# A change to a kernel

A Trainium2 kernel in raw Bass. Each change is traced through the code before it is run; then its result is given, and at the end why.

## The inputs

From the reference program:

~~~python
kernel_name = 'mk_gnn_preln_d1_gnn_r16_673c24'
~~~

The reference program's inputs, by name, type and shape:

~~~text
x: float32 [1024, 512]
src: int32 [16384]
dst: int32 [16384]
L0_gnn_cond: float32 [16, 256, 512]
L0_gnn_bn_w: float32 [512]
L0_gnn_bn_b: float32 [512]
L0_gnn_gcn_in_w: float32 [512, 512]
L0_gnn_gcn_in_b: float32 [512]
L0_gnn_gcn_out_w: float32 [512, 512]
L0_gnn_gcn_out_b: float32 [512]
L0_gnn_Wq: float32 [4, 512, 512]
L0_gnn_Wk: float32 [4, 512, 512]
L0_gnn_Wv: float32 [4, 512, 512]
L0_gnn_Wo: float32 [4, 512, 512]
L0_gnn_ln2_w: float32 [4, 512]
L0_gnn_ln2_b: float32 [4, 512]
L0_gnn_ln3_w: float32 [4, 512]
L0_gnn_ln3_b: float32 [4, 512]
L0_gnn_geglu_w: float32 [4, 512, 4096]
L0_gnn_geglu_b: float32 [4, 4096]
L0_gnn_ffo_w: float32 [4, 2048, 512]
L0_gnn_ffo_b: float32 [4, 512]
~~~

## The kernel

This version passes the check below. Parts that the changes do not touch are left out, as marked.

~~~python
import concourse.bass as bass
from concourse import mybir
from contextlib import ExitStack
def gnn_preln_kernel(
    nc: bass.Bass,
    x: bass.AP,
    src: bass.AP,
    dst: bass.AP,
    condT: bass.AP,
    pieces: bass.AP,
    cols: bass.AP,
    rows: bass.AP,
    out: bass.AP,
):
    f32 = mybir.dt.float32
    f32r = mybir.dt.float32r
    f16 = mybir.dt.float16
    i32 = mybir.dt.int32
    i16 = mybir.dt.int16
    ALU = mybir.AluOpType
    ACT = mybir.ActivationFunctionType
    AX = mybir.AxisListType
    P = 128
    N, D = x.shape
    NT, KC = N // P, D // P
    GROUPS = condT.shape[0]
    M = condT.shape[3] // 2
    PAIRS = 4
    E = src.shape[0] * src.shape[1]
    CHUNKS = E // P
    HALF = N // 2
    L = (pieces.shape[0] - 10) // 32
    UNITS = GROUPS * PAIRS
    MG = 8
    PIECES = 4 * MG
    FIRST_PIECES = 10
    COL = {"bn_w": 0, "bn_b": 4, "ln2_w": 8, "ln2_b": 24, "ln3_w": 40, "ln3_b": 56, "geglu_b": 72}
    EPS = 1e-5
    FLUSHES = 3
    FLUSH = (CHUNKS + NT - 1) // FLUSHES
    SLOTS = CHUNKS + NT
    RING = 8
    HEAVY, PICKS = 1024.0, 32
    G_FIRST, G_STEP = 15, 14
    DIGIT, MID_LOW, MID_HIGH = 5776.0, 2880.0, 2880.0
    SHIFT, MINUS = 545.0, -238.5
    ROUND = 1.5 * 2.0 ** 23
    Q_SCALE = 0.125
    assert NT == GROUPS and L * 32 == 128 and FLUSH * FLUSHES == CHUNKS + NT - 1 and CHUNKS == P
    assert MID_LOW == MID_HIGH
    assert (E + N) * (1 + 2.0 ** -8) < HEAVY * (PICKS - 1)
    assert P * SHIFT * MINUS == -(MID_LOW + DIGIT * MID_HIGH) and FLUSH * P + 1 <= 2 * MID_LOW + 1
    assert (FLUSH * P + 1) * DIGIT - DIGIT * MID_HIGH - MID_LOW < 2.0 ** 24 and MID_LOW + DIGIT * MID_HIGH < 2.0 ** 24
    with ExitStack() as ctx:
        def sb(name, shape, dt, where=ctx):
            return where.enter_context(nc.sbuf_tensor(name, shape, dt))
        def sem(name):
            return ctx.enter_context(nc.semaphore(name))
        stage = sb("stage", [P, 2, 1024], f32)
        oT_hi = sb("oT_hi", [P, PAIRS, P], f32r)
        oT_lo = sb("oT_lo", [P, PAIRS, P], f32r)
        o_full = sb("o_full", [P, PAIRS, P], f32)
        full = sb("full", [P, 2, D], f32)
        bias_row = sb("bias_row", [P, D], f32)
        cols_sb = sb("cols_sb", [P, cols.shape[1]], f32)
        ident = sb("ident", [P, P], f32)
        mhalf = sb("mhalf", [P, NT], f32)
        stats = sb("stats", [P, 2, 6], f32)
        mv = sb("mv", [P, 2], f32)
        veps = sb("veps", [P, 1], f32)
        rstd = sb("rstd", [P, 1], f32)
        nmx = sb("nmx", [P, 2], f32)
        rsum = sb("rsum", [P, 2], f32)
        rinv = sb("rinv", [P, 2], f32)
        deg = sb("deg", [P, NT], f32)
        dinv = sb("dinv", [P, NT], f32)
        bn = sb("bn", [P, 8], f32)
        x_stats = sb("x_stats", [P, NT, 6], f32)
        x_mv = sb("x_mv", [P, NT, 2], f32)
        x_veps = sb("x_veps", [P, NT], f32)
        x_rstd = sb("x_rstd", [P, NT], f32)
# ... lines 82 to 105 left out
        (h,), (oh_s, oh_d, iota0, iota1, shift, minus, before, ones16, ind, ge, per_col, need_row), (_, raw0) = overlay(
            [("h", [P, NT, D], f32)],
            [("oh_s", [P, RING, P], f16), ("oh_d", [P, RING, HALF], f16), ("iota0", [P, SLOTS + 1], f16),
             ("iota1", [P, HALF], f16), ("shift", [P, HALF], f16), ("minus", [P, P], f16),
             ("before", [P, P], f16), ("ones16", [P, P], f16), ("ind", [P, NT, P], f16),
             ("ge", [P, SLOTS], f16), ("per_col", [P, NT], f16), ("need_row", [P, P], f16)],
            [("over_h", [P, 2, 1024], f32), ("raw0", [P, 2, 1024], f32)])
        (w_hi,), (_, pick1, lo_c1, xs_c1), (_, dig_h, xs_a) = overlay(
            [("w_hi", [P, 4, KC, D], f32r)],
            [("over_w", [P, KC, D], f32), ("pick1", [P, NT, PICKS], f32r), ("lo_c1", [P, N], f32r),
             ("xs_c1", [P, D], f32r)],
            [("over_wq_hi", [P, KC, D], f32), ("dig_h", [P, NT, HALF], f32), ("xs_a", [P, NT // 2, D], f32)])
# ... lines 118 to 183 left out
        def z_end(t):
            if t < 4:
                return stage[:, t // 2, t % 2 * D:(t % 2 + 1) * D]
# ... lines 187 to 204 left out
        stage_in = [sem("stage_in0"), sem("stage_in1")]
# ... lines 206 to 213 left out
        strip_ok, a_acc = sem("strip_ok"), sem("a_acc")
# ... lines 215 to 227 left out
        a_digit, a_low, a_dec = sem("a_digit"), sem("a_low"), sem("a_dec")
        xs_lo_odd, agg_half = sem("xs_lo_odd"), sem("agg_half")
        deg_mm, deg_ok, dinv_ok = sem("deg_mm"), sem("deg_ok"), sem("dinv_ok")
        g_mm, xs_ok, xs_hi_ok, xs_lo_ok, agg_mm, gcn_ok = (
            sem("g_mm"), sem("xs_ok"), sem("xs_hi_ok"), sem("xs_lo_ok"), sem("agg_mm"), sem("gcn_ok"))
        hT_mm = sem("hT_mm")
        w_hi_ok, w_ok = sem("w_hi_ok"), sem("w_ok")
        k_mm, k_hi_ok, k_ok = sem("k_mm"), sem("k_hi_ok"), sem("k_ok")
        v_mm, v_hi_ok, v_ok = sem("v_mm"), sem("v_hi_ok"), sem("v_ok")
        s_mm, mx_ok, exp_ok, rinv_ok, pn_ok = (sem("s_mm"), sem("mx_ok"), sem("exp_ok"), sem("rinv_ok"),
                                               sem("pn_ok"))
        t_mm, pT_hi_ok, pT_ok, pv_mm = sem("t_mm"), sem("pT_hi_ok"), sem("pT_ok"), sem("pv_mm")
        z2_ok, t2_mm, full2_ok, x2_hi_ok, x2_ok = (sem("z2_ok"), sem("t2_mm"), sem("full2_ok"),
                                                   sem("x2_hi_ok"), sem("x2_ok"))
        q_mm, q_ok, qt_mm, qb_hi_ok, qb_ok, qb_zero = (sem("q_mm"), sem("q_ok"), sem("qt_mm"),
                                                       sem("qb_hi_ok"), sem("qb_ok"), sem("qb_zero"))
        o_part_ok = sem("o_part_ok")
        o_hi_ok, o_ok, wo_mm, h_att, z3_ok, h_bias = (sem("o_hi_ok"), sem("o_ok"), sem("wo_mm"),
                                                      sem("h_att"), sem("z3_ok"), sem("h_bias"))
        t3_mm, full3_ok, x3_hi_ok, x3_ok = sem("t3_mm"), sem("full3_ok"), sem("x3_hi_ok"), sem("x3_ok")
        u_mm, gel_ok, ff_ok, f_hi_ok, f_ok, ffo_mm, h_ffo = (
            sem("u_mm"), sem("gel_ok"), sem("ff_ok"), sem("f_hi_ok"), sem("f_ok"), sem("ffo_mm"),
            sem("h_ffo"))
        block = ctx.enter_context(nc.Block())
        def wait_apart(eng, on, value):
            eng.wait_ge(on, value)
            eng.sem_inc(waited, 1)
        def bits(ap):
            return ap.bitcast(f32)
        T3_BANK = [6, 6, 1, 1, 0, 0, 4, 5]
        def step_bank(j, a, s, v):
            return (6, 1)[v] if isinstance(j, int) and (j, a, s) == (0, 0, 0) else 2 * (s % 2) + v
        def attn_place(part, which, half):
            return (w_hi, w_lo)[part][:, which, 2 * half:2 * half + 2, :].rearrange("p k n -> p (k n)")
        def up_place(part, a, r):
            return (wg_hi, wg_lo)[part][:, a, 2 * r:2 * r + 2].rearrange("p k v n -> p (k v n)")
        def mlp_place(part, j, a, s):
            if s == 0:
                return (wf_hi, wf_lo)[part][:, a].rearrange("p c n -> p (c n)")
            if s == 3 or (isinstance(j, int) and 2 * j + a == MG - 1):
                return attn_place(part, j, a)
            return up_place(part, 1 - a, s - 1)
        @block.sync
        def _(sp):
            sp.dma_start(ends_i[:, 0, :], src).then_inc(ends_in, 16)
            sp.dma_start(ends_i[:, 1, :], dst).then_inc(ends_in, 16)
            for half in range(2):
                r = slice(half * NT // 2, (half + 1) * NT // 2)
                sp.dma_start(x1[:, r, :], x.rearrange("(t p) d -> p t d", p=P)[:, r, :]).then_inc(x_in[half], 16)
            sp.dma_start(cols_sb[:, :], cols).then_inc(cols_in, 16)
            sp.dma_start(bias_row[:, :], rows[0:1, :].partition_broadcast(P)).then_inc(row_in, 16)
            def piece(n, slot, first=False):
                if not first:
                    sp.wait_ge(w_ok, n - 1)
                sp.dma_start(stage[:, slot, :], pieces[n]).then_inc(stage_in[slot], 16)
            piece(0, 0, True)
            piece(1, 1, True)
            for n in range(2, 4):
                piece(n, n % 2)
            for n in range(4, 6):
                piece(n, n % 2)
# ... lines 289 to 299 stand in the diff
                sp.dma_start(stage[:, :, :].rearrange("p a n -> p (a n)"),
                             condT[g].rearrange("p k n -> p (k n)")).then_inc(raw_in, 16)
            sp.wait_ge(c_lo, 2)
            load_raw(1)
            sp.wait_ge(gcn_ok, NT)
            sp.dma_start(bias_row[:, :], rows[1:2, :].partition_broadcast(P)).then_inc(row_in, 16)
            with sp.Fori(0, L) as l:
                with sp.Fori(2, GROUPS) as g:
                    sp.wait_ge(c_lo, 2 * GROUPS * l + 2 * g)
                    load_raw(g)
                wait_apart(sp, c_lo, 2 * GROUPS * l + 2 * GROUPS)
                with sp.Fori(0, MG // 2) as j:
                    for a in range(2):
                        for r in range(4):
                            n = FIRST_PIECES + PIECES * l + 8 * j + 4 * a + r
                            sp.wait_ge(w_ok, n - 1)
                            sp.dma_start(stage[:, r % 2, :], pieces[n]).then_inc(stage_in[r % 2], 16)
                sp.wait_ge(h_bias, GROUPS * l + GROUPS)
                sp.dma_start(bias_row[:, :], rows[bass.ds(2 + l, 1), :].partition_broadcast(P)).then_inc(row_in, 16)
                sp.wait_ge(w_ok, FIRST_PIECES + PIECES * l + PIECES)
                load_raw(0)
                wait_apart(sp, c_lo, 2 * GROUPS * l + 2 * GROUPS + 2)
                load_raw(1)
            sp.wait_ge(ffo_mm, 64 * L - NT)
            sp.dma_start(at16b[:, :, :].rearrange("p t n -> p (t n)"), at_s).then_inc(at_in, 16)
            sp.wait_ge(w_ok, FIRST_PIECES + PIECES * L)
            for half, buf in enumerate((xs_a, xs_b)):
                r = slice(half * NT // 2, (half + 1) * NT // 2)
                sp.dma_start(buf[:, :, :], x.rearrange("(t p) d -> p t d", p=P)[:, r, :])\
                  .then_inc(res_in[half], 16)
            for t in range(NT):
                sp.wait_ge(res_ok, t + 1)
                sp.dma_start(out[t * P:(t + 1) * P, :], h[:, t, :]).then_inc(out_done, 16)
            sp.wait_ge(out_done, 16 * NT)
            sp.wait_ge(raw_in, 16 * GROUPS * L + 32)
            sp.wait_ge(at_out, 16)
        @block.gpsimd
        def _(pool):
            pool.sem_inc(f_ok, 2)
            pool.sem_inc(x3_ok, 2)
            pool.memset(ident[:, :], 0.0).then_inc(const_ok, 1)
            pool.memset(mhalf[:, :], -0.5).then_inc(const_ok, 1)
# ... lines 342 to 363 left out
            def w_low(n, slot, hi, lo):
                pool.wait_ge(w_hi_ok, n + 1)
                pool.tensor_tensor(lo, stage[:, slot, :], bits(hi), ALU.subtract).then_inc(w_ok, 1)
# ... lines 367 to 371 left out
            for half in range(2):
# ... lines 373 to 381 left out
                if half == 0:
                    w_low(0, 0, attn_place(0, 0, 0), attn_place(1, 0, 0))
# ... lines 384 to 392 left out
            def xs_split(use, step):
                for t in range(0, NT, step):
                    pool.wait_ge(xs_hi_ok, NT * use + t + 1)
                    pool.tensor_tensor(xs_lo[:, t, :], xs_of(use, t), bits(xs_hi[:, t, :]), ALU.subtract)\
                        .then_inc(xs_lo_ok, 1)
# ... lines 398 to 400 left out
            with pool.Fori(0, L) as l:
# ... lines 402 to 427 left out
                def weights_low(j, a, s):
                    w_low(FIRST_PIECES + PIECES * l + 8 * j + 4 * a + 2 + s, s % 2,
# ... lines 430 to 463 left out
        def _(act):
            def w_high(n, slot, place):
                wait_apart(act, stage_in[slot], 8 * n + (16 if slot == 0 else 8))
                act.activation(place, stage[:, slot, :], ACT.Copy).then_inc(w_hi_ok, 1)
            def cond_high(n, slot, part, raw):
                act.activation(cond_hi[slot][:, 2 * part:2 * part + 2, :].rearrange("p k n -> p (k n)"), raw[:, part, :],
# ... lines 470 to 526 left out
            for n in range(2):
                w_high(n, n, attn_place(0, 0, n))
# ... lines 529 to 543 left out
            for t in range(NT):
                first = G_FIRST + 1 + G_STEP * t
                signs(first, min(first + G_STEP, CHUNKS))
                if t == 0:
                    act.wait_ge(dinv_ok, 1)
                xs_of_g(t)
            def a_digits(f):
                place = [counts[:, t, HALF:N] if f == 0 else dig_h[:, t, :] for t in range(NT)]
                def cut_at(t):
                    if f == 2:
                        act.wait_ge(a_acc, 2 * t + 2)
                    act.activation(place[t], ps[:, t, :], ACT.Copy, bias=ROUND, scale=1 / DIGIT).then_inc(a_digit, 1)
                def high(t):
                    act.wait_ge(a_dec, t + 1)
                    act.activation(at_hi[:, t, :], at16[:, t, :], ACT.Copy, bias=FLUSHES * MID_LOW,
                                   accum_out=rows_sum[:, t:t + 1]).then_inc(a_hi, 1)
                act.wait_ge(oh_used, CHUNKS + FLUSH * (f + 1))
                for t in range(NT):
                    cut_at(t)
                    if f == 2 and t in (3, 5):
                        high(t // 2 - 1)
                if f == 2:
                    for t in range(2, NT):
                        high(t)
            def code_square(j):
                if j >= 2 * RING:
                    act.wait_ge(oh_used, CHUNKS + j - 2 * RING + 1)
                act.activation(ring_of(j)[0][:, j % RING, :], iota0[:, 0:P], ACT.Square, bias=minus_of[:, j:j + 1])\
                    .then_inc(square_ok, 1)
            def code_weigh(j):
                place = ring_of(j)[0][:, j % RING, :]
                act.wait_ge(square_ok, codes_by_scalar(j))
                act.activation(place, place, ACT.Relu, scale=-DIGIT, bias=srt[:, 2, j:j + 1])\
                    .then_inc(code_ok, 1)
            act.wait_ge(srt_ok, 9)
            for f in range(FLUSHES):
                coded = [j for j in range(FLUSH * f, FLUSH * (f + 1)) if coded_by_scalar(j)]
                code_square(coded[0])
                for j, ahead in zip(coded, coded[1:]):
                    code_square(ahead)
                    code_weigh(j)
                    if f == 1 and j == coded[len(coded) // 2]:
# ... lines 586 to 594 stand in the diff
            for part in range(2):
                cond_high(0, 0, part, raw0)
            act.wait_ge(at_out, 16)
            act.wait_ge(agg_mm, NT)
            with act.Fori(0, L) as l:
                def raw_here(n):
                    wait_apart(act, raw_in, 16 * GROUPS * l + 16 * n + 16)
                def v_high(u, mc, slot, bank=V_BANK):
                    act.wait_ge(v_mm, u + 1)
                    act.activation(v_hi[:, slot, mc, :], ps[:, bank, :], ACT.Copy).then_inc(v_hi_ok, 1)
                def k_high(u):
                    act.wait_ge(k_mm, u + 1)
                    act.activation(kT_hi[:, :], ps[:, K_BANK, :], ACT.Copy).then_inc(k_hi_ok, 1)
                def x2_high(g):
                    act.wait_ge(full2_ok, g + 1)
                    act.activation(xT2_hi[:, :, :].rearrange("p k n -> p (k n)"), full[:, 0, :], ACT.Copy)\
                        .then_inc(x2_hi_ok, 1)
                def q_copy(g):
                    act.wait_ge(q_mm, g + 1)
                    act.activation(q_sb[:, :], ps[:, Y_BANK, :], ACT.Copy, scale=Q_SCALE).then_inc(q_ok, 1)
                def q_high(g):
                    act.wait_ge(qt_mm, g + 1)
                    for e in range(2):
                        r = slice(64 * e, 64 * e + 64)
                        last = act.activation(
                            qbd_hi[r, :, :, r],
                            ps[r, X_BANK, :].rearrange("d (p b n) -> d p b n", p=PAIRS, b=2), ACT.Copy)
                    last.then_inc(qb_hi_ok, 1)
                def o_high(g):
                    act.wait_ge(o_part_ok, 2 + PAIRS * g + PAIRS)
                    act.activation(oT_hi[:, :, :], o_full[:, :, :], ACT.Copy).then_inc(o_hi_ok, 1)
                def x3_high(t):
                    act.wait_ge(t3_mm, NT * l + t + 1)
                    wait_apart(act, x3_ok, NT * l + t + 1)
                    for k in range(KC):
                        last = act.activation(full[:, t % 2, k * P:(k + 1) * P],
                                              ps[:, T3_BANK[t], k * P:(k + 1) * P], ACT.Identity,
                                              scale=cols_sb[:, bass.ds(COL["ln3_w"] + KC * l + k, 1)],
                                              bias=cols_sb[:, bass.ds(COL["ln3_b"] + KC * l + k, 1)])
                    last.then_inc(full3_ok, 1)
                    act.wait_ge(full3_ok, NT * l + t + 1)
                    act.activation(xT3_hi[t // 4][:, :, t % 4 * P:(t % 4 + 1) * P],
                                   full[:, t % 2, :].rearrange("p (k n) -> p k n", n=P), ACT.Copy)\
                        .then_inc(x3_hi_ok, 1)
                def up_high(r):
                    w_high(FIRST_PIECES + PIECES * l + r, r, up_place(0, 0, r))
# ... lines 641 to 681 left out
                def body(g, par, last=False, ahead=True):
                    u, gg = UNITS * l + PAIRS * g, GROUPS * l + g
                    for p in range(1, 4):
                        unit(u + p, gg, p, par, last)
                        if ahead and p == 2:
                            raw_here(g + 2)
                            cond_high(g + 2, par, 0, stage)
                        if ahead and p == 3:
                            cond_high(g + 2, par, 1, stage)
# ... lines 691 to 693 left out
                for part in range(2):
                    cond_high(1, 1, part, stage)
# ... lines 696 to 710 left out
                def gelu(j, a, s, weights=True):
# ... lines 712 to 715 left out
                    if weights:
                        w_high(FIRST_PIECES + PIECES * l + 8 * j + 4 * a + 2 + s, s % 2, mlp_place(0, j, a, s))
# ... lines 718 to 742 left out
                for part in range(2):
                    cond_high(GROUPS, 0, part, stage)
            act.wait_ge(w_ok, FIRST_PIECES + PIECES * L)
# ... lines 746 to 752 left out
            for t in range(NT):
                act.activation(at_hi[:, t, :], at16b[:, t, :], ACT.Copy, bias=FLUSHES * MID_LOW)\
# ... lines 755 to 765 left out
        def _(dve):
# ... lines 767 to 827 left out
            def strips():
                dve.memset(strip[:, 0:3 * P], 0.0).then_inc(strip_ok, 1)
                dve.tensor_scalar(strip[:, 3 * P:], iota1[:, :], index[:, 0:1], None, ALU.is_equal).then_inc(strip_ok, 1)
                dve.tensor_scalar(one_of[1], iota1[:, 0:P], index[:, 0:1], DIGIT, ALU.is_equal, ALU.mult)\
                    .then_inc(strip_ok, 1)
            def z1_by_vector(t):
                dve.wait_ge(x_rs, 8)
                dve.tensor_scalar(z1[:, t, :], x1[:, t, :], x_rstd[:, t:t + 1], x_nm[:, t:t + 1], ALU.mult, ALU.add)\
                    .then_inc(x0_far, 1)
            def batch_stats(half):
                dve.wait_ge(x0T_ok, NT // 2 * (half + 1))
                for k in range(KC):
                    last = dve.bn_stats(x_stats[:, 2 * k + half, :], x0T[:, k, half * HALF:(half + 1) * HALF])
                last.then_inc(b_ln, KC // 2)
                if half:
                    dve.wait_ge(b_ln, KC)
                    for k in range(KC):
                        dve.bn_aggr(x_mv[:, k, :], x_stats[:, 2 * k:2 * k + 2, :].rearrange("p a s -> p (a s)"))\
                            .then_inc(b_ln, 1)
            def batch_scale():
                dve.wait_ge(b_rs, 2)
                dve.wait_ge(cols_in, 16)
                sc, sh = bn[:, 0:KC], bn[:, KC:2 * KC]
                dve.tensor_tensor(sc, x_veps[:, KC:2 * KC], cols_sb[:, COL["bn_w"]:COL["bn_w"] + KC], ALU.mult)\
                    .then_inc(bn_ok, 1)
                dve.wait_ge(bn_ok, 1)
                dve.tensor_tensor(sh, x_mv[:, 0:KC, 0], sc, ALU.mult).then_inc(bn_ok, 1)
                dve.wait_ge(bn_ok, 2)
                dve.tensor_tensor(sh, cols_sb[:, COL["bn_b"]:COL["bn_b"] + KC], sh, ALU.subtract).then_inc(bn_ok, 1)
            def scatter(c):
                if c >= RING:
                    dve.wait_ge(oh_used, c - RING + 1)
                dve.tensor_scalar(oh_d[:, c % RING, 2 * P:4 * P].bitcast(f32), lane_of, lane[:, c:c + 1],
                                  pay_word[:, c:c + 1], ALU.is_equal, ALU.mult).then_inc(oh_ok, 1)
            def cond_low(n, slot, part, raw):
                wait_apart(dve, c_hi, 2 * n + part + 1)
                place = slice(2 * part, 2 * part + 2)
                dve.tensor_tensor(cond_lo[slot][:, place, :].rearrange("p k n -> p (k n)"), raw[:, part, :],
                                  bits(cond_hi[slot][:, place, :].rearrange("p k n -> p (k n)")), ALU.subtract)\
                    .then_inc(c_lo, 1)
            def xs_low(t):
                dve.wait_ge(xs_hi_ok, t + 1)
                dve.tensor_tensor(xs_lo[:, t, :], xs_of(0, t), bits(xs_hi[:, t, :]), ALU.subtract).then_inc(xs_lo_ok, 1)
            def first_w_low(n):
                dve.wait_ge(w_hi_ok, n + 1)
                which = max(n - 2, 0) // 2
                dve.tensor_tensor(attn_place(1, which, n % 2), stage[:, n % 2, :], bits(attn_place(0, which, n % 2)),
                                  ALU.subtract).then_inc(w_ok, 1)
            def low_equal():
                dve.wait_ge(d_low_ok, 1)
                dve.tensor_scalar(d_low[:, :, :], d_low[:, :, :], 0.0, None, ALU.is_equal).then_inc(d_oh_ok, 1)
            def y_of(k):
                dve.wait_ge(bn_ok, 3)
                dve.tensor_scalar(y_place(k), x0T[:, k, :], bn[:, k:k + 1], bn[:, KC + k:KC + k + 1], ALU.mult, ALU.add)\
                    .then_inc(bnf_ok, 1)
            def y_low(k):
                if k < 2:
                    dve.wait_ge(bnf_ok, k + 1)
                else:
                    dve.wait_ge(y_far, k - 1)
                dve.wait_ge(y_hi, k + 1)
                dve.tensor_tensor(yT_lo[:, k, :], y_place(k), bits(yT_hi[:, k, :]), ALU.subtract).then_inc(y_lo, 1)
            def scatters(first, end):
                for c in range(first, end):
                    scatter(c)
            x_stats_of(1)
            dve.wait_ge(pay_ok, 3)
            dve.wait_ge(pos_ok, 5)
            scatters(0, 8)
            for t in range(4, NT):
                z1_by_vector(t)
            low_equal()
            batch_stats(0)
            batch_stats(1)
            scatters(8, G_FIRST + 1)
            batch_scale()
            for k in range(2):
                y_of(k)
            for k in range(2):
                y_low(k)
            dve.wait_ge(w_ok, 1)
            first_w_low(1)
            for k in range(2, KC):
                y_low(k)
            for c in range(G_FIRST + 1, CHUNKS):
                scatter(c)
                if c == G_FIRST + 6:
                    dve.wait_ge(deg_mm, 1)
                    dve.tensor_scalar(stairs[0:32, 0:32], ps[0:32, 2, 0:32], 0.5, None, ALU.mult).then_inc(stairs_ok, 1)
                    dve.tensor_scalar(stairs[0:32, 32:33], ps[0:32, 2, 0:1], -0.5, None, ALU.mult).then_inc(stairs_ok, 1)
                    dve.wait_ge(stairs_ok, 2)
# ... lines 919 to 948 left out
            def one_hots(j):
                n, slot = CHUNKS + j, j % RING
                s_place, d_place = ring_of(j)
                if j >= 2 * RING:
                    dve.wait_ge(oh_used, n - 2 * RING + 1)
                if not coded_by_scalar(j):
                    dve.tensor_scalar(s_place[:, slot, :], iota0[:, 0:P], of[:, j:j + 1], w[:, j:j + 1],
                                      ALU.is_equal, ALU.mult)
                dve.tensor_scalar(d_place[:, slot, :], iota1[:, :], to[:, j:j + 1], None, ALU.is_equal)\
                    .then_inc(oh_ok, 1)
            def take_low(f, t):
                dve.wait_ge(a_digit, NT * f + t + 1)
                if f == 0:
                    dve.scalar_tensor_tensor(low_sum(t), digit(counts[:, t, HALF:N]), -DIGIT, ps[:, t, :],
                                             ALU.mult, ALU.add).then_inc(a_low, 1)
                else:
                    dve.scalar_tensor_tensor(low_of(t), digit(dig_h[:, t, :]), -DIGIT, ps[:, t, :],
                                             ALU.mult, ALU.add).then_inc(a_low, 1)
            def add_middle(t):
                low, high = low_sum(t), counts[:, t, HALF:N]
                dve.wait_ge(a_low, NT + t + 1)
                dve.tensor_tensor(low, low, low_of(t), ALU.add).then_inc(a_acc, 1)
                dve.tensor_tensor(high, digit(high), digit(dig_h[:, t, :]), ALU.add).then_inc(a_acc, 1)
            def at_low(t, use=0):
                dve.wait_ge(a_hi, NT * use + t + 1)
                dve.scalar_tensor_tensor(at_lo[:, t, :], (at16, at16b)[use][:, t, :], FLUSHES * MID_LOW,
                                         bits(at_hi[:, t, :]), ALU.add, ALU.subtract).then_inc(a_lo, 1)
            def add_last(t):
                low, high = slice(0, HALF), slice(HALF, N)
                dve.wait_ge(a_acc, 2 * t + 2)
                dve.tensor_tensor(at16[:, t, high], digit(dig_h[:, t, :]), counts[:, t, high], ALU.add)
                dve.wait_ge(a_low, NT * FLUSHES - NT + t + 1)
                dve.tensor_tensor(at16[:, t, low], low_of(t), low_sum(t), ALU.add).then_inc(a_dec, 1)
            for j in range(FLUSH * FLUSHES):
                one_hots(j)
                if j == 1:
                    xs_low(NT - 1)
                if j in (80, 83):
                    first_w_low(2 + (j - 80) // 3)
                if j >= FLUSH and j % FLUSH == 2 * RING - 1:
                    for t in range(NT):
                        take_low(j // FLUSH - 1, t)
# ... lines 991 to 1013 stand in the diff
                dve.tensor_tensor(pick[use][:, :, :], seats[:, :].unsqueeze(1).broadcast_to([P, NT, PICKS]),
                                  seat[:, :].unsqueeze(2).broadcast_to([P, NT, PICKS]), ALU.is_equal)\
                    .then_inc(pick_ok, 1)
            def take_picked(use, n):
# ... lines 1018 to 1034 stand in the diff
                cond_low(0, 0, part, raw0)
            dve.wait_ge(c_lo, 2)
            def gcn(use):
                if use:
                    for half in range(2):
                        for t in range(half * NT // 2, (half + 1) * NT // 2):
                            dve.wait_ge(g_mm, NT * use + t + 1)
                            dve.tensor_scalar(xs_of(use, t), ps[:, t, :], dinv[:, t:t + 1], None, ALU.mult)\
                                .then_inc(xs_ok, 1)
                        for t in range(half * NT // 2 + 1, (half + 1) * NT // 2, 2):
                            dve.wait_ge(xs_hi_ok, NT * use + t + 1)
                            dve.tensor_tensor(xs_lo[:, t, :], xs_of(use, t), bits(xs_hi[:, t, :]), ALU.subtract)\
                                .then_inc(xs_lo_odd, 1)
                    pick_rows(1)
                    take_picked(1, 0)
                    for t in range(NT):
                        dve.wait_ge(x_end_ok, t + 1)
                        dve.scalar_tensor_tensor(z_end(t), z_end(t), 0.0, x_end(t), ALU.max, ALU.add).then_inc(x1_ok, 1)
                    for n in range(1, 3):
                        take_picked(1, n)
                dve.wait_ge(row_in, 16 if use == 0 else 16 * (L + 2))
                for t in range(NT):
                    dve.wait_ge(agg_mm, NT * use + t + 1)
                    dve.scalar_tensor_tensor(h[:, t, :], ps[:, t, :], dinv[:, t:t + 1], bias_row[:, :],
                                             ALU.mult, ALU.add).then_inc(gcn_ok, 1)
                    if not use and t == 1:
                        dve.wait_ge(gcn_ok, 1)
                        norm_stats(0, [h[:, 0, :]])
                    if use:
                        dve.wait_ge(gcn_ok, NT + t + 1)
                        dve.wait_ge(x1_ok, t + 1)
                        dve.tensor_tensor(h[:, t, :], h[:, t, :], z_end(t), ALU.add).then_inc(res_ok, 1)
            def z2_of(g, k, place=z2):
                norm_wait(k)
                dve.tensor_scalar(place[:, :], h[:, g, :], mv[:, 0:1], rstd[:, 0:1],
                                  ALU.subtract, ALU.mult).then_inc(z2_ok, 1)
            gcn(0)
            dve.wait_ge(gcn_ok, NT)
            z2_of(0, 0, z2_first)
            with dve.Fori(0, L) as l:
                norm0 = 2 * NT * l
                def v_low(u, mc, slot, bank=V_BANK):
                    dve.wait_ge(v_hi_ok, u + 1)
                    dve.tensor_tensor(v_lo[:, slot, mc, :], ps[:, bank, :], bits(v_hi[:, slot, mc, :]),
# ... lines 1079 to 1176 left out
                def up_low(r):
                    n = FIRST_PIECES + PIECES * l + r
                    wait_apart(dve, w_hi_ok, n + 1)
                    dve.tensor_tensor(up_place(1, 0, r), stage[:, r, :], bits(up_place(0, 0, r)), ALU.subtract)\
# ... lines 1181 to 1192 left out
                def body(g, par, last=False, ahead=True):
# ... lines 1194 to 1196 left out
                    if ahead:
                        cond_low(GROUPS * l + g + 2, par, 0, stage)
                    if not last:
                        unit(u + 4, gg + 1, 0, 1 - par, t=g + 1)
                        if ahead:
                            cond_low(GROUPS * l + g + 2, par, 1, stage)
# ... lines 1203 to 1210 left out
                cond_low(GROUPS * l + 1, 1, 0, stage)
                k_low(UNITS * l)
                cond_low(GROUPS * l + 1, 1, 1, stage)
# ... lines 1214 to 1262 left out
                for part in range(2):
                    cond_low(GROUPS * l + GROUPS, 0, part, stage)
# ... lines 1265 to 1272 left out
            for t in range(NT):
                at_low(t, use=1)
            gcn(1)
        @block.tensor
        def _(pe):
# ... lines 1278 to 1366 left out
            for j in range(FLUSH * FLUSHES):
# ... lines 1368 to 1373 left out
                n, slot = CHUNKS + j, j % RING
# ... lines 1375 to 1378 left out
                pe.matmul(sums[:, bass.ds(at[j % RING], HALF)], s_place[:, slot, :], d_place[:, slot, :],
                          start=False, stop=False, skip_group_check=True).then_inc(oh_used, 1)
            def aggregate(use):
                spare = NT - 1
# ... lines 1383 to 1386 left out
                def half(t, which):
                    for s in range(which * NT // 2, (which + 1) * NT // 2):
                        last = one(s, t)
                    return last
                def lower(t):
                    pe.matmul(ps[:, t, :], lo_c[use][0:PICKS, t * P:(t + 1) * P], xs_c[use][0:PICKS, :],
                              start=False, stop=True).then_inc(agg_mm, 1)
                def has(s):
                    pe.wait_ge(a_hi, NT * use + s + 1)
                    if use:
                        pe.wait_ge((xs_lo_ok, xs_lo_odd)[s % 2], (NT if s % 2 == 0 else 0) + s // 2 + 1)
                    else:
                        pe.wait_ge(xs_lo_ok, s + 1)
                def free(t):
                    if use:
                        pe.wait_ge(xs_ok, NT * use + t + 1)
                    else:
                        pe.wait_ge(a_low, NT * FLUSHES - NT + t + 1)
                def order():
                    free(spare)
                    pe.wait_ge(const_ok, 7)
                    pe.wait_ge(before_ok, 2)
                    pe.wait_ge(heavy_ok, 1)
                    pe.matmul(ps[:, spare, 0:NT], later[:, :], heavy[:, :], start=True, stop=False)
                    for n in range(1, NT):
                        last = pe.matmul(ps[:, spare, n:NT], ones_u[:, :], heavy[:, 0:NT - n], start=False,
                                         stop=(n == NT - 1))
                    last.then_inc(order_mm, 1)
                def gather(n):
                    if n == 0:
                        free(spare)
                        pe.wait_ge(pick_ok, use + 1)
                        pe.wait_ge(a_lo, NT * use + NT)
                    else:
                        pe.wait_ge(picked, 3 * use + n)
                    for s in range(NT):
                        rows = xs_hi[:, s, :] if n == 2 else at_lo[:, s, n * HALF:(n + 1) * HALF]
                        last = pe.matmul(ps[0:PICKS, spare, :], pick[use][:, s, :], rows, start=(s == 0),
                                         stop=(s == NT - 1))
                    last.then_inc(pick_mm, 1)
                for s, tiles in ((0, range(0, 6)), (1, range(0, 6)), (0, range(6, spare)), (1, range(6, spare)),
                                 (2, range(spare)), (3, range(spare))):
                    has(s)
                    for t in tiles:
                        if s == 0:
                            free(t)
                        one(s, t)
                    if use and (s, len(tiles)) == (1, 6):
                        gather(0)
                if use:
                    gather(1)
# ... lines 1438 to 1456 stand in the diff
                    half(0, 1)
                    gather(2)
                    half(1, 1)
                    pe.wait_ge(picked, 6)
                    lower(0)
                    lower(1)
                    for t in range(2, spare):
                        half(t, 1)
                        lower(t)
                    for which in range(2):
                        half(spare, which)
                    lower(spare)
            aggregate(0)
            pe.wait_ge(gcn_ok, V_BANK + 2)
            with pe.Fori(0, L) as l:
                def k_product(u, p, slot):
                    r = slice(p * P, (p + 1) * P)
                    product(ps[:, K_BANK, :], [(w_hi[:, 1, k, r], w_lo[:, 1, k, r],
                                                cond_hi[slot][:, k, :], cond_lo[slot][:, k, :])
                                               for k in range(KC)]).then_inc(k_mm, 1)
                def v_product(u, mc, slot, bank=V_BANK):
                    if u is not None:
                        pe.wait_ge(v_ok, u)
                    r = slice(mc * P, (mc + 1) * P)
                    product(ps[:, bank, :], [(cond_hi[slot][:, k, r], cond_lo[slot][:, k, r],
                                                w_hi[:, 2, k, :], w_lo[:, 2, k, :])
                                               for k in range(KC)]).then_inc(v_mm, 1)
                def s_product(u, g, p):
                    pe.wait_ge(k_ok, u + 1)
                    if p == 0:
                        pe.wait_ge(qb_ok, g + 1)
                    for b in range(2):
                        r = slice(b * M, (b + 1) * M)
                        last = product(ps[:, S_BANK, r], [(qbd_hi[:, p, b, :], qbd_lo[:, p, b, :],
                                                           kT_hi[:, r], kT_lo[:, r])])
                    last.then_inc(s_mm, 1)
                def p_transpose(u):
                    pe.wait_ge(pn_ok, u + 1)
                    for b in range(2):
                        for c in range(2):
                            i = 2 * b + c
# ... lines 1498 to 1500 left out
                def pv_product(u, p, slot):
                    pe.wait_ge(pT_ok, u + 1)
                    pe.wait_ge(o_part_ok, u + 1)
                    for b in range(2):
# ... lines 1505 to 1507 left out
                        pe.matmul(both, v_hi[:, slot, 2 * b, r], pT[:, 2 * b, :, :].rearrange("p t n -> p (t n)"),
                                  start=True, stop=False)
                        for c in range(2):
                            pe.matmul(upper, v_lo[:, slot, 2 * b + c, r], pT[:, 2 * b + c, 0, :],
                                      start=False, stop=False)
                        last = pe.matmul(both, v_hi[:, slot, 2 * b + 1, r],
# ... lines 1514 to 1553 left out
                def unit(u, g, p, par, last=False, first=False, opens_last=False, group0=False):
# ... lines 1555 to 1562 left out
                    if p == 3 and last:
                        pe.wait_ge(w_ok, FIRST_PIECES + PIECES * l + 2)
# ... lines 1565 to 1603 left out
                pe.wait_ge(w_ok, PIECES * l + FIRST_PIECES)
# ... lines 1605 to 1624 left out
                def mlp_up(j, a):
                    pe.wait_ge(w_ok, FIRST_PIECES + PIECES * l + 8 * j + 4 * a + 1)
                    for s in range(4):
                        mlp_step(j, a, s)
                def mlp_down(j, a, first=False):
                    pe.wait_ge(w_ok, FIRST_PIECES + PIECES * l + 8 * j + 4 * a + 3)
# ... lines 1631 to 1667 left out
            pe.wait_ge(w_ok, FIRST_PIECES + PIECES * L)
# ... lines 1669 to 1672 left out
def _arrays(inputs):
# ... lines 1674 to 1681 left out
    pieces = square(a["gcn_in_w"]) + [p for m in attention[0] for p in m]
    for l in range(L):
        up = a["geglu_w"][l].reshape(2, 2, P, 2, 8, 256).transpose(4, 0, 2, 1, 3, 5).reshape(8, 2, P, 1024)
        down = a["ffo_w"][l].reshape(8, 2, P, D).transpose(0, 2, 1, 3).reshape(8, P, 1024)
        pieces += [up[0, 0], up[0, 1]]
        for q in range(8):
            pieces += [down[q], *(up[q + 1] if q < 7 else []), attention[l + 1][q // 2][q % 2]]
# ... lines 1689 to 1692 left out
    return {"x": a["x"], "src": a["src"].reshape(P, -1), "dst": a["dst"].reshape(P, -1), "condT": cond,
            "pieces": np.stack(pieces), "cols": cols, "rows": rows}
# ... lines 1695 to 1709 left out
~~~

## The check

Each version is built for the chip and then run in the instruction-level simulator with its race detector on. The run must end, and the outputs must be finite and agree with the reference within bounds. A version can fail by a data race, a semaphore race, a deadlock, NaN or inf, wrong values, a read of memory that it has not written, or a refusal by the build. The simulator fills memory that was never written with NaN and refuses most reads of bytes that still belong to an earlier tile.

## Change 1, to the kernel above

~~~diff
--- before.py
+++ after.py
@@ -289,11 +289,10 @@
             sp.wait_ge(oh_used, CHUNKS + FLUSH * FLUSHES)
             sp.dma_start(raw0[:, :, :].rearrange("p a n -> p (a n)"), condT[0].rearrange("p k n -> p (k n)"))\
               .then_inc(raw_in, 16)
-            for n in range(6, 8):
-                piece(n, n % 2)
+            piece(6, 0)
             sp.wait_ge(a_dec, NT)
             sp.dma_start(at_s, at16[:, :, :].rearrange("p t n -> p (t n)")).then_inc(at_out, 16)
-            for n in range(8, FIRST_PIECES):
+            for n in range(7, FIRST_PIECES):
                 piece(n, n % 2)
             sp.wait_ge(w_ok, FIRST_PIECES)
             def load_raw(g):
@@ -586,9 +585,12 @@
                         for n in range(2, 4):
                             w_high(n, n % 2, attn_place(0, 0, n % 2))
                 code_weigh(coded[-1])
+                if f == FLUSHES - 1:
+                    act.wait_ge(xs_lo_ok, NT)
+                    for n in range(4, 6):
+                        w_high(n, n % 2, attn_place(0, (n - 2) // 2, n % 2))
                 a_digits(f)
-            act.wait_ge(xs_lo_ok, NT)
-            for n in range(4, FIRST_PIECES):
+            for n in range(6, FIRST_PIECES):
                 w_high(n, n % 2, attn_place(0, (n - 2) // 2, n % 2))
             act.wait_ge(agg_half, 1)
             act.wait_ge(raw_in, 16)
@@ -991,23 +993,6 @@
                     if j // FLUSH == 2:
                         for t in range(NT):
                             add_middle(t)
-            last = FLUSHES - 1
-            take_low(last, 0)
-            add_last(0)
-            for t in range(1, 4):
-                take_low(last, t)
-            at_low(0)
-            add_last(1)
-            for t in range(4, 6):
-                take_low(last, t)
-            at_low(1)
-            for t in range(6, NT):
-                take_low(last, t)
-            add_last(2)
-            for t in range(2, NT):
-                if t + 1 < NT:
-                    add_last(t + 1)
-                at_low(t)
             def pick_rows(use):
                 dve.wait_ge(seat_ok, 1)
                 dve.wait_ge(iota_ok, 4)
@@ -1018,17 +1003,37 @@
                 dve.wait_ge(pick_mm, 3 * use + n + 1)
                 out = xs_c[use][0:PICKS, :] if n == 2 else lo_c[use][0:PICKS, n * HALF:(n + 1) * HALF]
                 dve.tensor_copy(out, ps[0:PICKS, NT - 1, :]).then_inc(picked, 1)
+            last = FLUSHES - 1
+            first_w_low(4)
+            take_low(last, 0)
+            add_last(0)
+            for t in range(1, 4):
+                take_low(last, t)
+            add_last(1)
+            for t in range(4, 6):
+                take_low(last, t)
+            add_last(2)
+            for t in range(6, NT):
+                take_low(last, t)
+            for t in range(3, NT):
+                add_last(t)
+            at_low(0)
             dve.wait_ge(a_hi, NT)
             dve.tensor_scalar(heavy[:, :], rows_sum[:, :], HEAVY, None, ALU.is_ge).then_inc(heavy_ok, 1)
-            first_w_low(4)
+            for t in range(1, 3):
+                at_low(t)
             dve.wait_ge(order_mm, 1)
             dve.wait_ge(heavy_ok, 1)
             dve.scalar_tensor_tensor(seat[:, :], ps[:, NT - 1, 0:NT], 1.0, heavy[:, :], ALU.add, ALU.mult)\
                 .then_inc(seat_ok, 1)
             pick_rows(0)
-            for n in range(5, 8):
-                first_w_low(n)
-                take_picked(0, n - 5)
+            for t in range(3, NT):
+                at_low(t)
+            first_w_low(5)
+            for n in range(3):
+                take_picked(0, n)
+                if n < 2:
+                    first_w_low(6 + n)
             for n in range(8, FIRST_PIECES):
                 first_w_low(n)
             for part in range(2):
@@ -1438,19 +1443,16 @@
                 for s in range(NT // 2, NT):
                     has(s)
                 if use == 0:
-                    half(0, 1)
-                    half(1, 1)
                     order()
-                    for t in range(2, 5):
+                    for t in range(4):
                         half(t, 1)
-                        gather(t - 2)
-                    half(5, 1)
+                    for t in range(4, spare):
+                        gather(t - 4)
+                        half(t, 1)
                     pe.wait_ge(picked, 3)
                     half(spare, 0).then_inc(agg_half, 1)
-                    for t in range(0, 6):
+                    for t in range(spare):
                         lower(t)
-                    half(6, 1)
-                    lower(6)
                     half(spare, 1)
                     lower(spare)
                 else:
~~~

### Trace

1. Hunks in diff order.
 - Sync: piece 6 stays ahead of the `a_dec` wait and the `at_s` store. Piece 7 moves after them. Touches `stage`, `stage_in`, `w_ok`.
 - Scalar: at `f == FLUSHES - 1`, `w_high(4)` and `w_high(5)` now run before `a_digits(2)`, with the `xs_lo_ok` wait in front. Touches `stage`, `w_hi[:, 1]`, `w_hi_ok`. The later loop starts at 6.
 - Vector: the block of `take_low`/`add_last`/`at_low` moves below `pick_rows`/`take_picked` and is reordered. `first_w_low(4)` comes first, and 5 to 7 are interleaved elsewhere. Touches `w_lo`, `dig_h`, `at16`, `at_lo`, `heavy`, `seat`.
 - Tensor: `order()` and the `half`/`gather`/`lower` order change. Touches PSUM banks 0 to 7, `order_mm`, `pick_mm`, `agg_half`, `agg_mm`.

2. Sync and stage slots. `piece(n)` waits `w_ok >= n-1`, so piece 4 needs 3, piece 5 needs 4, piece 6 needs 5 and piece 7 needs 6. Is there a cycle with the `a_dec` wait? Piece 6 needs `first_w_low(4)`, which Vector runs first in its new section. That needs `w_hi_ok >= 5`, from `w_high(4)`, which needs `stage_in[0] >= 8*4+16 = 48`: pieces 0, 2 and 4. Piece 4 needs `w_ok` 3, given by `first_w_low(2)` at j = 80. Piece 5 needs 4, given at j = 83. `w_high(5)` needs `stage_in[1] >= 48`: pieces 1, 3 and 5. All are met, and the `a_dec` wait is met by eight `add_last` calls that do not need piece 7. No cycle here.

3. Scalar digits against Vector. `a_digits(2)` cuts t = 0..3, then `high(0)` waits `a_dec >= 1`. Vector gives that by `take_low(2,0)` (`a_digit >= 17`) and `add_last(0)`. Next come cuts 4 and 5, then `high(1)` waits `a_dec >= 2`. Vector takes 1..3 (`a_digit` 20, already cut) and runs `add_last(1)`. Cuts 6 and 7 follow, then `high(2..7)` need `a_dec` 3..8, all provided before `at_low(0)`. The chain ends.

4. What bytes does `w_high(4)` write? `attn_place(0, (4-2)//2, 0)` is `w_hi[:, 1, 0:2, :]`. From `assert ... CHUNKS == P` and the shapes, P = 128. Four P-wide column blocks fill one 512-float PSUM bank in `full`/`ps` use, so D = 512 and KC = 4; `stage` slots of 1024 floats match `2*D`. With `NT` = 8 banks (`ps[:, NT - 1, :]` as spare, two ranges of four), N = 1024 and HALF = 512. So `w_hi` `[P, 4, KC, D]` is 4 × 8192 = 32768 bytes per partition, and `w_hi[:, 1, 0:2]` is bytes 8192 to 12287. `w_high(5)` writes `w_hi[:, 1, 2:4]`, bytes 12288 to 16383.

5. What else lives there? The overlay's third list is `over_wq_hi [P, KC, D]` (8192 bytes), `dig_h [P, NT, HALF]` (16384 bytes) and `xs_a [P, NT // 2, D]` (8192 bytes). The sum is 32768, exactly `w_hi`. The placeholder `over_wq_hi` shows that the list is laid out in sequence. So `dig_h` covers `w_hi[:, 1]` and `w_hi[:, 2]`. `dig_h[:, t]` is 2048 bytes from 8192 + 2048t: t = 0, 1 lie under piece 4, and t = 2, 3 lie under piece 5. The body of `overlay` is left out; the list sizes fit only this reading.

6. Is `dig_h` dead when `w_high(4)` runs? In `a_digits(f)`, `place = [counts[:, t, HALF:N] if f == 0 else dig_h[:, t, :] ...]`. With f = 2 the digits go to `dig_h`, and this now runs after `w_high(4)` and `w_high(5)`. Before the change both followed `a_digits(2)`, whose last `high` waits `a_dec >= 8`, so every `add_last` read of `dig_h` was complete. That protection has gone from pieces 4 and 5.

7. Earlier readers of `dig_h`: `add_middle(t)` reads the f = 1 digits at j = 105 (45·2 + 15). `w_high(4)` has no direct `a_acc` wait. The last coded squares wait `oh_used` of about CHUNKS + j - 15, with j in the last flush and probably near 134; that matmul's one-hots are issued behind `add_middle` on the Vector queue. This probably orders them indirectly, though `codes_by_scalar` is unseen. It is not the deciding place.

8. The write by `cut_at(0)` against the read by `first_w_low(4)`. Vector: `dve.wait_ge(w_hi_ok, 5)`, then a subtract reading `bits(attn_place(0, 1, 0))`, bytes 8192 to 12287. Scalar, after `w_high(5)`: `act.wait_ge(oh_used, CHUNKS + FLUSH * 3)`, i.e. 263, then `act.wait_ge(a_acc, 2)`, then the activation into `dig_h[:, 0, :]`, bytes 8192 to 10239. Does either wait follow `first_w_low(4)`? `oh_used` 263 needs only one-hots up to j = 134, which precede it on Vector. `a_acc` 16 is reached at j = 105. Scalar never waits on `w_ok` there. Nothing orders the two accesses, and the same holds for `cut_at(1)` at 10240.

9. Can the schedule rescue it? The Trainium skill's overview page says the engines run independently and synchronise only through semaphores, so no order exists. Whatever the timing, `w_hi[:, 1, 0:4]` afterwards holds the rounded digits of t = 0..3 instead of the K weights. `first_w_low(5)`, now after `at_low(7)`, also reads digits instead of weights. `k_product` later reads `w_hi[:, 1, k, r]`, so values would also be wrong even with a lucky order.

10. Remaining places. `first_w_low(4)` writes `w_lo[:, 1, 0:2]` earlier than before; what overlays `w_lo` is in left-out lines, so nothing is claimed. `pick_rows` and `take_picked` moved only as definitions. Tensor: `order()` needs `heavy_ok`, which follows `a_hi` 8, already waited by `has(7)`. `gather(0)` needs `pick_ok` 1 and `a_lo` 8; Vector runs `pick_rows(0)` then `at_low(3..7)` without needing Tensor. `gather(1)` and `gather(2)` need `picked` 1 and 2, and `first_w_low(6)` between takes needs piece 6, staged after `w_ok` 5. `first_w_low(7)` follows `take_picked(0, 1)` and needs piece 7, which waits `w_ok` 6 and `a_dec` 8, both given. `lower(t)` for t < 7 follows `picked` 3. No hang appears.

11. Weighing. No deadlock is found ahead of `a_digits(2)`. The first fault is the unordered pair in step 8: Scalar's write of `dig_h[:, 0:2]` against Vector's read of the same bytes as `w_hi[:, 1, 0:2]`. It exists on every schedule because no semaphore chain links them. Wrong K weights come second. The forecast is a data race.

Verdict before the run: it fails with a data race (chance of passing: 4 in 100).

### Result

The version failed with a data race.

~~~text
RaceCondition: Single-core race (core 0)
WRITE(dig_h) without proper synchronization with prior op READ(w_hi) which is DVE instruction #446, but this WRITE is only synchronized with DVE instructions through #445.
Prior Instruction I-3238 : DVE TensorTensor wait:S[w_hi_ok]>=5 out=[dt.float32r@w_lo_set+2048:[[8192, 128], [1, 1024]]] in=[dt.float32@stage_set:[[2048, 128], [1, 1024]], dt.float32@w_hi_set+2048:[[8192, 128], [1, 1024]]] op=AluOpType.subtract  update:S[w_ok]++1
Current Instruction I-1427 : ACT Activation wait:S[a_acc]>=2 out=[dt.float32@dig_h_set:[[4096, 128], [1, 512]]] in=[dt.float32@ps_set:[[4096, 128], [1, 512]], 12582912, 0.00017313019390581717, 0] func=ActivationFunctionType.Copy  update:S[a_digit]++1
~~~

## Trying a fix

Step 8: WRITE(dig_h), I-1427, is `cut_at(0)` after `a_acc` >= 2; READ(w_hi), I-3238, is `first_w_low(4)`, DVE #446. This repair puts `w_high(4)` and `w_high(5)` behind `a_digits(2)`, and `first_w_low(4)` then has to stand behind every `add_last`, or `a_dec` deadlocks.

~~~diff
--- before.py
+++ after.py
@@ -586,10 +586,7 @@
                             w_high(n, n % 2, attn_place(0, 0, n % 2))
                 code_weigh(coded[-1])
-                if f == FLUSHES - 1:
-                    act.wait_ge(xs_lo_ok, NT)
-                    for n in range(4, 6):
-                        w_high(n, n % 2, attn_place(0, (n - 2) // 2, n % 2))
                 a_digits(f)
-            for n in range(6, FIRST_PIECES):
+            act.wait_ge(xs_lo_ok, NT)
+            for n in range(4, FIRST_PIECES):
                 w_high(n, n % 2, attn_place(0, (n - 2) // 2, n % 2))
             act.wait_ge(agg_half, 1)
@@ -1005,5 +1002,4 @@
                 dve.tensor_copy(out, ps[0:PICKS, NT - 1, :]).then_inc(picked, 1)
             last = FLUSHES - 1
-            first_w_low(4)
             take_low(last, 0)
             add_last(0)
@@ -1030,5 +1026,6 @@
             for t in range(3, NT):
                 at_low(t)
-            first_w_low(5)
+            for n in range(4, 6):
+                first_w_low(n)
             for n in range(3):
                 take_picked(0, n)
~~~

The last `high` waits for `a_dec` 8, so all `dig_h` reads end before `w_high(4)` writes. `first_w_low(4)` follows every `at_low`, as in the passing kernel, and piece 6 waits for `w_ok` 5 without closing a cycle. The split counts keep their order. The remaining risk is an unseen overlay under `pick[0]` or `seat`, now written before `at_low(3)`, and the new Tensor order; both look moderate to small. Chance of passing: 85 in 100.

The patched version passed the check.

The pass confirms that `w_high(4)` and `w_high(5)` behind `a_digits(2)`, with `first_w_low(4)` moved back to match, cure the race; the patched version was not run on a chip. It gives up the early copy of pieces 4 and 5 into `w_hi` and keeps the rest of the change. The `a_dec` argument asks for `first_w_low(4)` behind the `add_last` calls only; placing it behind every `at_low` too may be more order than needed.

## Why change 1 failed

The deciding rule is that engines are ordered only by semaphores; it comes from a skill page. In the original kernel `w_high(4)` and `w_high(5)` followed `a_digits(2)` in Scalar's program, and its last `high` waits for `a_dec` 8, so every `add_last` had read its digits. A chip would be harmed: Scalar's own program order overwrites the K weights with digits, which the code settles (not run).

The trace in hindsight. The forecast was right. Step 8 decided it, resting on the layout of step 5. In step 10, "moved only as definitions" is false for `pick_rows`, since the call `pick_rows(0)` now stands before `at_low(3)`. In the same step, "without needing Tensor" is too strong, since `pick_rows(0)` comes behind the `order_mm` wait, which Tensor's earlier `order()` meets. The offset 2048 and the row length 8192 in the message confirm the byte arithmetic of step 4, and its pairing of `dig_h` with `w_hi` bears out the layout of step 5, which relied on the left-out body of `overlay`. Step 7 guessed ("probably near 134") with `coded_by_scalar` unseen; this run reported no race there before the one named. The wrong K weights of step 9 were never reached in the run; the patched version lacks them, since pieces 4 and 5 are written after `a_digits(2)`. Step 10 left the overlay of `w_lo` open, and neither run settles it, because the patched version no longer writes `w_lo[:, 1, 0:2]` early. Its finding that the new Tensor order does not hang agrees with the patched version, which keeps that order and passed.

To carry over. When a load into an overlaid buffer is moved earlier, add up the overlay in bytes and look for every later read or write of the old tenant, on the moving engine too, and for the wait or program order that used to separate them.
